# A change to a kernel

A Trainium2 kernel in raw Bass. Each change is traced through the code before it is run; then its result is given, and at the end why.

## The inputs

From the reference program:

~~~python
kernel_name = 'mk_conv_attn_hybrid_d2_conv_nchw256_r4_55dfe7'
~~~

The reference program's inputs, by name, type and shape:

~~~text
x: float32 [32, 64, 56, 56]
L0_conv_weight: float32 [64, 64, 3, 3]
L1_attn_W_q: float32 [64, 32]
L1_attn_W_k: float32 [64, 32]
L1_attn_W_v: float32 [64, 32]
L1_attn_W_o: float32 [32, 64]
L1_attn_b_o: float32 [64]
L1_ffn_Wr: float32 [64, 8]
L1_ffn_br: float32 [8]
L1_ffn_W1: float32 [8, 64, 64]
L1_ffn_b1: float32 [8, 64]
L1_ffn_g1: float32 [8, 64]
L1_ffn_be1: float32 [8, 64]
L1_ffn_m1: float32 [8, 64]
L1_ffn_v1: float32 [8, 64]
L1_ffn_W2: float32 [8, 64, 64]
L1_ffn_b2: float32 [8, 64]
L1_ffn_g2: float32 [8, 64]
L1_ffn_be2: float32 [8, 64]
L1_ffn_m2: float32 [8, 64]
L1_ffn_v2: float32 [8, 64]
L1_ffn_Wo: float32 [8, 64, 64]
L1_ffn_bo: float32 [8, 64]
~~~

## The kernel

This version passes the check below. Parts that the changes do not touch are left out, as marked.

~~~python
import numpy as np
import concourse.bass as bass
from concourse import mybir
from contextlib import ExitStack
F32, F32R = mybir.dt.float32, mybir.dt.float32r
ALU, ACT, AX = mybir.AluOpType, mybir.ActivationFunctionType, mybir.AxisListType
P = 128
C = 64
HW = 56
PAIRS = HW // 2
HALF = PAIRS * HW
S = 2 * HALF
U = 32
HID, EXP = 64, 8
EP = EXP // 2
CH = 4
CW = HALF // CH
CP = PAIRS // CH
QC = 8
QW = HALF // QC
KB = -(-S // P)
SP = KB * P
MC = 7
MW = S // MC
KS = 3 * U
MR = 4
NMR = -(-KB // MR)
AHEAD = 5
PADW = HW + 2
RB = -(-HALF // P)
RW = RB * P
SCALE = 1.0 / float(np.sqrt(U))
N_M0 = 4 * CH + AHEAD * MR * MC + AHEAD
N_M = 4 * CH + KB * MC + NMR
# ... lines 35 to 64 stand in the diff
    order += [(at + 1, "normalize", "moments", ()), (at + 5 + lag, "normalize", "pair", ()), (at + 8 + lag, "normalize", "shift", ())]
    order += [(at + 12 + 4 * r + lag, "normalize", "pad", (r,)) for r in range(CH)]
    at = CONV_AT
    for kind, q in (("conv", 0), ("mean", 0), ("conv", 1), ("var", 0), ("mean", 1), ("conv", 2), ("var", 1), ("mean", 2),
# ... lines 69 to 74 stand in the diff
    border = at + 12
    ahead = AHEAD * MR
    for b in range(KB):
        start, blocks, places, stage = (border, ahead, SLOT - 6 - border, "prepare") if b < ahead else (0.5, KB - ahead, border - 6, "attend")
        for m in range(MC):
            place = start + (b % ahead * MC + m) * places / (blocks * MC)
            order.append((place, stage, "max", (b, m)))
        if b % MR == MR - 1 or b == KB - 1:
            order.append((place + 1.3, stage, "blockmax", (b // MR,)))
            order.append((place + 2.6, stage, "negate", (b // MR,)))
            order.append((place + 4.2, stage, "row", (b // MR,)))
    return sorted(order, key=lambda entry: entry[0])
def rows_needed(c):
    return -(-(c + 1) * 2 * QW // (P * MR))
class Place:
    def __init__(self, slot, use, after):
        self.slot, self.use, self.after = slot, use, after
# ... lines 92 to 98 left out
    def count(self, per, n):
        return self.c * per + n if self.t is None else self.t * (2 * per) + (self.c * per + n)
    def number(self):
        return self.c if self.t is None else self.t * 2 + self.c
def wait(engine, semaphore, value):
    if not isinstance(value, int) or value > 0:
        engine.wait_ge(semaphore, value)
def wait_apart(engine, semaphore, value, passed):
    wait(engine, semaphore, value)
    engine.sem_inc(passed, 1)
ACT_LAG = 0.8
def walk(engine, images, lag, step):
    order = timeline(lag)
    def slot(normalize, prepare, attend, norms):
        stages = {"normalize": normalize, "prepare": prepare, "attend": attend, "norms": norms}
        uses, after = {}, {}
        for _, stage, kind, args in order:
            if stages[stage] is not None:
                if kind in ("proj", "max", "row"):
                    uses[kind, args] = len(uses)
                elif kind == "blockmax":
                    after[kind, args] = uses["max", (min(args[0] * MR + MR, KB) - 1, MC - 1)] + 1
                elif kind == "score" and args[1] == 0:
                    needed = rows_needed(args[0]) - 1
                    after[kind, args] = 0 if needed < AHEAD else uses["row", (needed,)] + 1
        at = attend if attend is not None else norms
        for _, stage, kind, args in order:
            if stages[stage] is not None:
                place = Place(None if attend is None and norms is None else at, uses.get((kind, args)), after.get((kind, args)))
                step(stage, kind, stages[stage], place, *args)
# ... lines 129 to 139 left out
def attention_phase(nc, images, x, conv_w, w_q, w_k, w_v, w_o, b_o, ident_in, block_in, pair_in, t2_dram, hi_dram, lo_dram, ident, feat):
    x_rows = x.rearrange("i c (r a) w -> i a c r w", a=2)
    x_flat = x.rearrange("i c h w -> i c (h w)")
    ctx = ExitStack()
    with ctx:
        def sb(name, shape, dt=F32):
            return ctx.enter_context(nc.sbuf_tensor(name, shape, dt))
        def sem(name):
            return ctx.enter_context(nc.semaphore(name))
# ... lines 149 to 161 stand in the diff
        pad = sb("pad", [P, HW + 2, PADW], F32R)
        stats, mv, mv2 = sb("stats", [P, MC, 6]), sb("mv", [P, 2]), sb("mv2", [P, 2])
        gm, gsq, gvar, gln, gs, gb = (sb(n, [P, 2]) for n in ("gm", "gsq", "gvar", "gln", "gs", "gb"))
        tres, xn = sb("tres", [P, HALF]), sb("xn", [P, HALF])
        sq, rstd = sb("sq", [P, 2, CW]), sb("rstd", [P, 2, CW])
# ... lines 167 to 176 stand in the diff
        xn2 = sb("xn2", [P, HALF])
        sq2, rstd2 = sb("sq2", [P, 2, CW]), sb("rstd2", [P, 2, CW])
        hi, lo = sb("hi", [P, HALF], F32R), sb("lo", [P, HALF], F32R)
        pb = [ctx.enter_context(nc.psum_tensor(f"bank{j}", [P, 512], F32)) for j in range(8)]
        s_bank, o_bank, m_bank, x0, x1 = pb[0:3], pb[3], pb[4:6], pb[6], pb[7]
        conv_loaded, loaded_w, weights_ready, setup = sem("conv_loaded"), sem("loaded_w"), sem("weights_ready"), sem("setup")
        signs_ready, conv_turned, fills_done = sem("signs_ready"), sem("conv_turned"), sem("fills_done")
        x_loaded, xpk_loaded = sem("x_loaded"), sem("xpk_loaded")
        dve_chain, pool_chain, dve_passed, pool_passed = sem("dve_chain"), sem("pool_chain"), sem("dve_passed"), sem("pool_passed")
        moments_ready, pair_done, gvar_ready, gln_ready, gs_ready, gb_ready = (
            sem(n) for n in ("moments_ready", "pair_done", "gvar_ready", "gln_ready", "gs_ready", "gb_ready"))
# ... lines 188 to 193 stand in the diff
        s_done, p_ready, o_done, o_saved, proj_done, t2_ready = (sem(n) for n in ("s_done", "p_ready", "o_done", "o_saved", "proj_done", "t2_ready"))
        mean2_done, cent2_ready, sq2_ready, var2_done, rln2_ready, rstd2_ready, xn2_ready, feat_ready, hi_ready, lo_ready = (
            sem(n) for n in ("mean2_done", "cent2_ready", "sq2_ready", "var2_done", "rln2_ready", "rstd2_ready", "xn2_ready", "feat_ready", "hi_ready", "lo_ready"))
        t2_stored, hi_stored, lo_stored = sem("t2_stored"), sem("hi_stored"), sem("lo_stored")
        def proj_cols(tile, part, q, n):
            if n < 2:
                return tile[part, 0:S].rearrange("p (c a i) -> p c a i", a=2, i=QW)[:, q * CW // QW:(q + 1) * CW // QW, n, :]
            return tile[part, (n - 2) * HALF + q * CW:(n - 2) * HALF + (q + 1) * CW]
        def piece(tile, q):
            return tile[:, q * CW:(q + 1) * CW]
        with nc.Block() as block1:
            @block1.sync
# ... lines 206 to 212 stand in the diff
                for h in range(2):
                    rows = slice(h * C, (h + 1) * C)
                    for r in range(4):
                        load(wq_st[rows, r, :], w_q)
                        load(wk_st[rows, r, :], w_k)
# ... lines 218 to 225 stand in the diff
                        sp.wait_ge(pad_hi, image.count(CH, 0))
                        sp.wait_ge(pad_lo, image.count(CH, 0))
                        sp.wait_ge(tres_ready, image.count(CH, 0))
                    src = x_flat[bass.ds(n, 1)].rearrange("i c n -> (i c) n")
                    for h in range(2):
                        sp.dma_start(xin[h * C:(h + 1) * C, :], src).then_inc(x_loaded, 16)
                    for h in range(2):
                        sp.dma_start(xpk[h * C:(h + 1) * C, :].rearrange("c (r w) -> c r w", w=HW),
                                     x_rows[bass.ds(n, 1), h].rearrange("i c r w -> (i c) r w")).then_inc(xpk_loaded, 16)
                def store(image):
                    n, par = image.number(), image.parity
                    def to(dram):
                        return dram[bass.ds(n, 1)].rearrange("i a c n -> (i a c) n")
                    sp.wait_ge(t2_ready, image.count(4 * QC, 4 * QC))
                    sp.dma_start(to(t2_dram), t2[:, par, :]).then_inc(t2_stored, 16)
                    sp.wait_ge(hi_ready, image.count(CH, CH))
                    sp.dma_start(to(hi_dram), hi[:].bitcast(F32)).then_inc(hi_stored, 16)
                    sp.wait_ge(lo_ready, image.count(CH, CH))
                    sp.dma_start(to(lo_dram), lo[:].bitcast(F32)).then_inc(lo_stored, 16)
# ... lines 245 to 251 left out
                with sp.Fori(0, loops) as t:
# ... lines 253 to 257 left out
                sp.wait_ge(t2_stored, 16 * images)
                sp.wait_ge(hi_stored, 16 * images)
                sp.wait_ge(lo_stored, 16 * images)
            @block1.gpsimd
            def _(gp):
                gp.memset(wo_st[:], 0.0).then_inc(fills_done, 1)
                gp.memset(den_st[:], 0.0)
                gp.memset(pad[:].bitcast(F32), 0.0)
                gp.memset(conv_st[:].bitcast(F32), 0.0)
# ... lines 267 to 279 stand in the diff
                    if kind == "pad":
                        r, = a
                        rows = slice(r * HW // CH, (r + 1) * HW // CH)
                        cols = slice(r * S // CH, (r + 1) * S // CH)
                        wait_apart(gp, pad_hi, im.count(CH, r + 1), pool_passed)
                        gp.tensor_scalar(xin[:, cols], xin[:, cols], gs[:, 0:1], gb[:, 0:1], ALU.mult, ALU.add).then_inc(pool_chain, 1)
                        gp.wait_ge(pool_chain, im.count(CH, 1 + r))
# ... lines 287 to 304 stand in the diff
                        gp.tensor_tensor(piece(lo, q), piece(xn2, q), piece(hi, q).bitcast(F32), ALU.subtract).then_inc(lo_ready, 1)
                walk(gp, images, ACT_LAG, step)
            @block1.vector
# ... lines 308 to 328 stand in the diff
                    dve.wait_ge(conv_turned, tap + 1)
                    v.tensor_copy(conv_st[:, dy, dx, 0:C], m_bank[tap % 2][:, 0:C])
                    v.tensor_copy(conv_st[:, dy + 1, dx, C:P], m_bank[tap % 2][:, 0:C]).then_inc(weights_ready, 1)
                def step(stage, kind, im, place, *a):
                    par = im.parity
                    if kind == "max":
                        b, m = a
                        dve.wait_ge(m_done, place.m(place.use + 1))
                        v.tensor_reduce(part_max[:, b, m:m + 1], m_bank[place.bank()][:, 0:MW], AX.X, ALU.max).then_inc(m_used, 1)
                    elif kind == "blockmax":
                        r, = a
                        blocks = slice(r * MR, min((r + 1) * MR, KB))
                        dve.wait_ge(m_used, place.m(place.after))
                        v.tensor_reduce(block_max[:, blocks], part_max[:, blocks, :], AX.X, ALU.max).then_inc(negmax_ready, 1)
                    elif kind == "negate":
                        r, = a
                        blocks = slice(r * MR, min((r + 1) * MR, KB))
                        dve.wait_ge(negmax_ready, im.count(2 * NMR, 2 * r + 1))
                        v.tensor_scalar(neg_max[:, KS + blocks.start:KS + blocks.stop], block_max[:, blocks], -1.0, None, ALU.mult).then_inc(negmax_ready, 1)
                    elif kind == "row":
                        r, = a
                        n0, n1 = r * MR * P, min((r + 1) * MR * P, S)
                        dve.wait_ge(m_done, place.m(place.use + 1))
                        v.tensor_copy(qs[par][KS:KS + 1, n0:n1], m_bank[place.bank()][KS:KS + 1, 0:n1 - n0]).then_inc(m_used, 1)
                    elif stage == "normalize":
                        if kind == "stats":
# ... lines 355 to 357 left out
                            v.bn_stats(stats[:, m, :], xin[:, m * MW:(m + 1) * MW]).then_inc(dve_chain, 1)
                        elif kind == "moments":
                            wait_apart(dve, dve_chain, im.count(MC + 4, 2 + MC), dve_passed)
                            v.bn_aggr(mv[:], stats[:]).then_inc(dve_chain, 1)
                            dve.wait_ge(dve_chain, im.count(MC + 4, 2 + MC + 1))
                            v.tensor_copy(mv2[:, 0:1], mv[:, 0:1])
                            v.scalar_tensor_tensor(mv2[:, 1:2], mv[:, 0:1], mv[:, 0:1], mv[:, 1:2], ALU.mult, ALU.add).then_inc(moments_ready, 1)
                        elif kind == "pair":
                            dve.wait_ge(pair_done, im.count(1, 1))
                            v.tensor_copy(gm[:], x0[:, 0:2]).then_inc(dve_chain, 1)
                            dve.wait_ge(dve_chain, im.count(MC + 4, 2 + MC + 2))
                            v.tensor_tensor(gsq[:, 0:1], gm[:, 0:1], gm[:, 0:1], ALU.mult).then_inc(dve_chain, 1)
                            dve.wait_ge(dve_chain, im.count(MC + 4, 2 + MC + 3))
                            v.tensor_tensor(gvar[:, 0:1], gm[:, 1:2], gsq[:, 0:1], ALU.subtract).then_inc(gvar_ready, 1)
                        elif kind == "shift":
                            dve.wait_ge(gs_ready, im.count(1, 1))
                            v.tensor_scalar(gsq[:, 1:2], gm[:, 0:1], -1.0, None, ALU.mult).then_inc(dve_chain, 1)
                            dve.wait_ge(dve_chain, im.count(MC + 4, 2 + MC + 4))
                            v.tensor_tensor(gb[:, 0:1], gsq[:, 1:2], gs[:, 0:1], ALU.mult).then_inc(gb_ready, 1)
                    elif stage == "prepare":
                        if kind == "conv":
# ... lines 379 to 382 left out
                            v.tensor_tensor(piece(tres, q), x0[:, 0:CW], piece(xpk, q), ALU.add).then_inc(tres_ready, 1)
                        elif kind == "mean":
                            q, = a
                            dve.wait_ge(mean_done, im.count(CH, q + 1))
                            v.tensor_tensor(piece(xn, q), piece(tres, q), x0[:, 0:CW], ALU.subtract).then_inc(cent_ready, 1)
                        elif kind == "proj":
                            q, n = a
                            which = (qs, ks)[n // 2][par]
                            part = slice(U, 2 * U) if n < 2 else slice(2 * U, 3 * U)
                            dst, src = proj_cols(which, part, q, n), m_bank[place.bank()][part, 0:CW]
                            if n < 2:
                                src = src.rearrange("p (c i) -> p c i", i=QW)
                            dve.wait_ge(part_hi, im.count(4 * CH, 4 * q + n + 1))
                            v.tensor_tensor(dst, src, dst.bitcast(F32), ALU.subtract).then_inc(m_used, 1)
                    elif kind == "project":
                        c, = a
                        dve.wait_ge(proj_done, im.count(QC, c + 1))
                        if c == 0 and im.c:
                            wait(dve, t2_stored, im.count(16, -16))
                    elif kind == "divide":
                        c, n = a
                        cols = slice(c * QW, (c + 1) * QW)
                        if n < 2:
                            half = slice(n * QW // 2, (n + 1) * QW // 2)
                            v.reciprocal(rden[:, half], x1[:, QW + half.start:QW + half.stop]).then_inc(t2_ready, 1)
                            return
                        dve.wait_ge(t2_ready, im.count(4 * QC, 4 * c + n))
                        if n == 2:
                            v.tensor_tensor(onorm[:], x1[:, 0:QW], rden[:], ALU.mult).then_inc(t2_ready, 1)
                        else:
                            v.scalar_tensor_tensor(t2[:, par, cols], onorm[:], bo_col[:, 0:1], base[:, par, cols], ALU.add, ALU.add).then_inc(t2_ready, 1)
                    elif stage == "norms" and kind == "mean":
                        q, = a
                        if q == 0:
                            wait(dve, lo_ready, im.count(CH, 0))
                        dve.wait_ge(mean2_done, im.count(CH, q + 1))
                        v.tensor_tensor(piece(xn2, q), piece(t2[:, par, :], q), x1[:, 0:CW], ALU.subtract).then_inc(cent2_ready, 1)
                walk(dve, images, DVE_LAG, step)
            @block1.scalar
            def _(act):
# ... lines 423 to 425 left out
                def step(stage, kind, im, place, *a):
                    par = im.parity
                    if stage == "normalize":
                        if kind == "pair":
# ... lines 430 to 432 left out
                            s.activation(gs[:, 0:1], gln[:, 0:1], ACT.Exp, scale=-0.5).then_inc(gs_ready, 1)
                        elif kind == "pad":
                            r, = a
                            if r == 0:
                                act.wait_ge(gb_ready, im.count(1, 1))
                                wait(act, conv_done, im.count(CH, 0))
                            rows = slice(1 + r * HW // CH, 1 + (r + 1) * HW // CH)
                            cols = slice(r * S // CH, (r + 1) * S // CH)
                            s.activation(pad[:, rows, 1:1 + HW], xin[:, cols].rearrange("c (h w) -> c h w", w=HW), ACT.Identity,
                                         bias=gb[:, 0:1], scale=gs[:, 0:1]).then_inc(pad_hi, 1)
                    elif stage == "prepare":
                        if kind == "mean":
# ... lines 445 to 447 left out
                        elif kind == "var":
# ... lines 449 to 452 left out
                            s.activation(rstd[:, q % 2, :], rstd[:, q % 2, :], ACT.Exp, scale=-0.5).then_inc(rstd_ready, 1)
                        elif kind == "proj":
                            q, n = a
                            src = m_bank[place.bank()][0:KS, 0:CW]
                            if n < 2:
                                src = src.rearrange("p (c i) -> p c i", i=QW)
                            act.wait_ge(m_done, place.m(place.use + 1))
                            s.activation(proj_cols((qs, ks)[n // 2][par], slice(0, KS), q, n), src, ACT.Copy).then_inc(part_hi, 1)
                        elif kind == "values":
                            n, = a
                            act.wait_ge(v_done, im.count(2, n + 1))
                            b0, b1 = (0, 13) if n == 0 else (13, KB - 1)
                            last = s.activation(vs[par][:, b0:b1, 0:U], x0[:, 0:(b1 - b0) * U].rearrange("p (b u) -> p b u", u=U), ACT.Copy)
                            if n == 1:
                                last = s.activation(vs[par][0:S - b1 * P, b1, 0:U], x0[0:S - b1 * P, (b1 - b0) * U:(b1 - b0 + 1) * U], ACT.Copy)
                            last.then_inc(v_ready, 1)
                    elif kind == "score":
# ... lines 470 to 481 stand in the diff
                            s.activation(sq2[:, q % 2, :], piece(xn2, q), ACT.Square).then_inc(sq2_ready, 1)
                        elif kind == "var":
                            act.wait_ge(var2_done, im.count(CH, q + 1))
                            s.activation(rstd2[:, q % 2, :], x1[:, 0:CW], ACT.Ln, bias=eps5[:]).then_inc(rln2_ready, 1)
                            act.wait_ge(rln2_ready, im.count(CH, q + 1))
                            s.activation(rstd2[:, q % 2, :], rstd2[:, q % 2, :], ACT.Exp, scale=-0.5).then_inc(rstd2_ready, 1)
                        elif kind == "hi":
                            act.wait_ge(xn2_ready, im.count(CH, q + 1))
                            if q == 0:
                                wait(act, hi_stored, im.count(16, 0))
                            s.activation(piece(hi, q), piece(xn2, q), ACT.Copy).then_inc(hi_ready, 1)
                walk(act, images, ACT_LAG, step)
# ... lines 494 to 500 stand in the diff
                        pe.wait_ge(weights_ready, tap - 1)
                    mm(m_bank[tap % 2][:, 0:C], conv_sign[:, tap, :, :].rearrange("o h i -> o (h i)"), ident[0:C, 0:C], start=True, stop=True).then_inc(conv_turned, 1)
                pe.wait_ge(weights_ready, 9)
                pe.wait_ge(setup, 1)
                def step(stage, kind, im, place, *a):
                    par = im.parity
                    if kind == "max":
# ... lines 508 to 510 left out
                        wait(pe, m_used, place.m(place.use - 1))
                        mm(m_bank[place.bank()][:, 0:MW], qs[par][0:KS, b * P:(b + 1) * P], ks[par][0:KS, m * MW:(m + 1) * MW], start=True, stop=True).then_inc(m_done, 1)
                    elif kind == "row":
                        r, = a
                        pe.wait_ge(negmax_ready, im.count(2 * NMR, 2 * r + 2))
                        wait(pe, m_used, place.m(place.use - 1))
                        for b in range(r * MR, min((r + 1) * MR, KB)):
                            last = mm(m_bank[place.bank()][0:KS + 1, b % MR * P:(b % MR + 1) * P], neg_max[:, b:b + KS + 1], ident_r[:], start=True, stop=True)
                        last.then_inc(m_done, 1)
                    elif kind == "score":
# ... lines 521 to 542 stand in the diff
                        pe.wait_ge(o_saved, im.count(QC, c + 1))
                        if c == 0:
                            wait(pe, rln2_ready, im.count(CH, 0))
                        else:
                            pe.wait_ge(t2_ready, im.count(4 * QC, 4 * c - 1))
                        for n, weights in enumerate((wo_st, den_st)):
# ... lines 549 to 555 stand in the diff
                                pe.wait_ge(t2_ready, im.count(4 * QC, 4 * QC))
                            elif q == 1:
                                pe.wait_ge(cent2_ready, im.count(CH, 1))
                            else:
                                pe.wait_ge(rln2_ready, im.count(CH, q - 1))
                            mm(x1[:, 0:CW], block[:], piece(t2[:, par, :], q), start=True, stop=True).then_inc(mean2_done, 1)
                        elif kind == "var":
# ... lines 563 to 567 left out
                            mm(x1[:, 0:CW], block[:], sq2[:, q % 2, :], start=True, stop=True).then_inc(var2_done, 1)
                    elif kind == "pair":
                        pe.wait_ge(moments_ready, im.count(1, 1))
                        wait(pe, v_ready, im.count(2, 0))
                        mm(x0[:, 0:2], pair[:], mv2[:], start=True, stop=True).then_inc(pair_done, 1)
                    elif kind == "conv":
# ... lines 574 to 579 left out
                        for r in range(4):
                            for dx in range(3):
                                top = 2 * CP * q + r
                                last = mm(x0[:, 0:CW].rearrange("p (r w) -> p r w", w=HW), conv_st[:, r, dx, :],
                                          pad[:, top:top + 2 * CP - 1:2, dx:dx + HW], start=r + dx == 0, stop=r + dx == 5)
                        last.then_inc(conv_done, 1)
                    elif kind == "mean":
# ... lines 587 to 590 left out
                        mm(x0[:, 0:CW], block[:], piece(tres, q), start=True, stop=True).then_inc(mean_done, 1)
                    elif kind == "var":
# ... lines 593 to 598 left out
                        mm(x0[:, 0:CW], block[:], sq[:, q % 2, :], start=True, stop=True).then_inc(var_done, 1)
                    elif kind == "proj":
# ... lines 601 to 603 left out
                        wait(pe, m_used, place.m(place.use - 1))
                        h, weights = n % 2, (wq_st, wk_st)[n // 2]
                        rows = slice(h * C, (h + 1) * C)
                        mm(m_bank[place.bank()][:, 0:CW], weights[rows].rearrange("p r u -> p (r u)"), xn[rows, q * CW:(q + 1) * CW], start=True, stop=True).then_inc(m_done, 1)
                    elif kind == "values":
# ... lines 609 to 614 left out
                        b0, b1 = (0, 13) if n == 0 else (13, KB)
                        for b in range(b0, b1):
                            at, end = b * P, min((b + 1) * P, S)
                            while at < end:
                                h, row = at // HALF, at % P
                                stop = min(end, (h + 1) * HALF, at + (P if row == 0 else 64 if row == 64 else 32))
                                last = mm(x0[row:row + stop - at, (b - b0) * U:(b - b0 + 1) * U], xn[h * C:(h + 1) * C, at - h * HALF:stop - h * HALF],
                                          wv_st[h * C:(h + 1) * C, :], start=True, stop=True)
                                at = stop
                        last.then_inc(v_done, 1)
# ... lines 625 to 627 left out
def expert_phase(nc, images, w_r, b_r, w1, b1, g1, be1, m1, v1, w2, b2, g2, be2, m2, v2, w3, b3, select_in,
# ... lines 629 to 632 left out
    with ctx:
        def sb(name, shape, dt=F32):
            return ctx.enter_context(nc.sbuf_tensor(name, shape, dt))
        def sem(name):
            return ctx.enter_context(nc.semaphore(name))
# ... lines 638 to 644 left out
        cols = {n: sb("col_" + n, [P, EP]) for n in ("b1", "g1", "be1", "m1", "v1", "b2", "g2", "be2", "m2", "v2")}
# ... lines 646 to 659 left out
        pb = [ctx.enter_context(nc.psum_tensor(f"ebank{j}", [P, 2, 512], F32)) for j in range(4)]
        bank1, bank2, bank3, bank4 = pb
        b_bank = (bank2, bank4)
        loaded, filled, cols_ready, row_ready, chain, w_ready = (sem(n) for n in ("loaded2", "filled2", "cols_ready", "rows_ready2", "chain2", "w_ready2"))
        c2_ready, b3_done, logits_done, shift_ready, powers_ready, gates_ready, turned, turn_saved = (
            sem(n) for n in ("c2_ready", "b3_done", "logits_done", "shift_ready", "powers_ready", "gates_ready", "turned", "turn_saved"))
        half_done = sem("half_done")
        gate_done, gate_saved, gate_passed = sem("gate_done"), sem("gate_saved"), sem("gate_passed")
        xs_loaded, res_loaded = ([sem(f"{n}{p}") for p in range(2)] for n in ("xs_loaded", "res_loaded"))
        a_done, c_done, res_ready, fin_ready, stored = ([sem(f"{n}{p}") for p in range(2)] for n in ("a_done", "c_done", "res_ready", "fin_ready", "stored"))
        a_half, h1_ready, b_done, h2_ready = (
            sem(n) for n in ("a_half", "h1_ready", "b_done", "h2_ready"))
        TURN_BANKS = -(-NB // 4)
        with nc.Block() as block2:
            @block2.sync
            def _(sp):
                def load(dst, src):
                    sp.dma_start(dst, src).then_inc(loaded, 16)
                load(select[:], select_in)
                for h in range(2):
                    load(w1f[h * C:(h + 1) * C, :].rearrange("d (e h) -> d e h", h=HID), w1.rearrange("e d h -> d e h"))
                    load(wr_sb[h * C:(h + 1) * C, :], w_r)
                    load(w3f[h * C:(h + 1) * C, :, :], rows_of(w3)[h])
                    for name, src in (("b1", b1), ("g1", g1), ("be1", be1), ("m1", m1), ("v1", v1), ("b2", b2), ("g2", g2), ("be2", be2), ("m2", m2), ("v2", v2)):
                        sp.dma_start(cols[name][h * C:(h + 1) * C, :], src.rearrange("(e a) h -> a h e", a=2)[h], allow_slow_non_contiguous=True).then_inc(loaded, 16)
                load(b3f[:], b3)
                load(br_row[:], b_r.partition_broadcast(P))
                load(g2row[:], g2.rearrange("e k -> (e k)").partition_broadcast(P))
                load(v2row[:], v2.rearrange("e k -> (e k)").partition_broadcast(P))
                sp.wait_ge(filled, 1)
                for h in range(2):
                    load(w2f[h * C:(h + 1) * C, :, h * HID:(h + 1) * HID], rows_of(w2)[h])
# ... lines 692 to 698 left out
            def _(act):
# ... lines 700 to 703 left out
                s.activation(tmp["l1"][:], cols["v1"][:], ACT.Ln, bias=eps3[:])
                s.activation(tmp["l2"][:], cols["v2"][:], ACT.Ln, bias=eps3[:])
                s.activation(r2row[:], v2row[:], ACT.Ln, bias=eps3[:]).then_inc(row_ready, 1)
                act.wait_ge(row_ready, 1)
                s.activation(tmp["r1"][:], tmp["l1"][:], ACT.Exp, scale=-0.5)
                s.activation(tmp["r2"][:], tmp["l2"][:], ACT.Exp, scale=-0.5)
                s.activation(s2row[:], r2row[:], ACT.Exp, scale=-0.5).then_inc(row_ready, 1)
                act.wait_ge(shift_ready, 1)
                s.activation(powers[:], shifted[:], ACT.Exp).then_inc(powers_ready, 1)
            @block2.vector
            def _(dve):
# ... lines 715 to 723 left out
                v.tensor_tensor(w1l[:], w1f[:], w1h[:].bitcast(F32), ALU.subtract)
                dve.wait_ge(row_ready, 2)
                for n in "12":
                    v.tensor_tensor(tmp["s" + n][:], cols["g" + n][:], tmp["r" + n][:], ALU.mult)
# ... lines 728 to 733 left out
                for e in range(EXP):
                    rows = slice((e % 2) * HID, (e % 2 + 1) * HID)
                    last = v.tensor_copy(c2_st[rows, e // 2, e:e + 1], tmp["c2"][rows, e // 2:e // 2 + 1])
                last.then_inc(c2_ready, 1)
# ... lines 738 to 744 left out
                v.tensor_tensor(shifted[:], logits[:], top[:].rearrange("p (b e) -> p b e", e=1).broadcast_to([P, NB, EXP]), ALU.subtract).then_inc(shift_ready, 1)
# ... lines 746 to 754 left out
            def _(pe):
                mm = nc.tensor.matmul
                pe.wait_ge(c2_ready, 1)
                for e in range(EP):
                    last = mm(bank4[0:EXP, 0, 0:C], c2_st[:, e, :], w3f[:, e, :], start=e == 0, stop=e == EP - 1)
                last.then_inc(b3_done, 1)
                for b in range(NB):
                    if b == RB:
                        last.then_inc(half_done, 1)
                        pe.wait_ge(half_done, 1)
                    rows = slice(b // RB * C, (b // RB + 1) * C)
                    at = b % RB * P
                    last = mm(bank4[:, 1, b * EXP:(b + 1) * EXP], feat[rows, at:at + P], wr_sb[rows, :], start=True, stop=True)
                last.then_inc(logits_done, 1)
                pe.wait_ge(gates_ready, 1)
                for n in range(TURN_BANKS):
                    if n >= 2:
                        pe.wait_ge(turn_saved, n - 1)
                    for b in range(4 * n, min(4 * n + 4, NB)):
                        last = mm(bank3[0:EXP, n % 2, b % 4 * P:(b % 4 + 1) * P], gates[:, b, :], ident[:], start=True, stop=True)
                    last.then_inc(turned, 1)
# ... lines 776 to 778 left out
            def count(self, per, n):
                return self.half * (CH * groups * per) + self.r * (groups * per) + self.g * per + n
            def block_count(self, per, n):
                return self.half * (CH * per) + self.r * per + n
        def turns(engine, prologue, body, drain=None):
            with engine.Fori(0, 2) as half:
                with engine.Fori(0, CH) as r:
# ... lines 786 to 790 left out
                    if drain is not None:
                        drain(Turn(half, r, groups))
        def part(dram, turn, j):
            return dram[bass.ds(turn.g * 4 + j, 1), bass.ds(turn.half, 1), :, bass.ds(turn.r * CW, CW)].rearrange("i a c n -> (i a c) n")
        with nc.Block() as block3:
# ... lines 796 to 864 left out
            def _(pe):
                mm = nc.tensor.matmul
# ... lines 867 to 871 left out
                def layer1(turn, n):
# ... lines 873 to 876 left out
                    for j in range(2):
                        mm(bank1[:, j, 0:CW], w1h[:, e * P:(e + 1) * P], xs[:, 2 * p + j, :], start=True, stop=False)
                        last = mm(bank1[:, j, 0:CW], w1l[:, e * P:(e + 1) * P], xs[:, 2 * p + j, :], start=False, stop=True)
                    last.then_inc(a_half, 1)
                def layer2(turn, n):
# ... lines 882 to 884 left out
                    for j in range(2):
                        last = mm(b_bank[n % 2][:, j, 0:CW], w2f[:, n % EP, :], h1[:, n % 2, j, :], start=True, stop=True)
# ... lines 887 to 889 left out
                def layer3(turn, n):
# ... lines 891 to 894 left out
                    for j in range(2):
                        last = mm(bank3[j * C:(j + 1) * C, p, 0:CW], w3f[:, e, :], h2[:, n % 2, j, :], start=e == 0, stop=e == EP - 1)
# ... lines 897 to 910 left out
def build(nc, images, x, conv_w, w_q, w_k, w_v, w_o, b_o, w_r, b_r, w1, b1, g1, be1, m1, v1,
# ... lines 912 to 915 left out
    with nc.sbuf_tensor("ident", [P, P], F32) as ident, nc.sbuf_tensor("feat", [P, RW], F32) as feat:
# ... lines 917 to 930 left out
def kernel(**inputs):
# ... lines 932 to 935 left out
    for name, a in [(n, inputs[n]) for n in INPUTS] + list(constants().items()):
        a = np.ascontiguousarray(a)
        arrays[f"in_{name}_dram"] = a
        args.append(nc.dram_tensor(f"in_{name}_dram", a.shape, F32, kind="ExternalInput").ap())
# ... lines 940 to 944 left out
~~~

## The check

Each version is built for the chip and then run in the instruction-level simulator with its race detector on. The run must end, and the outputs must be finite and agree with the reference within bounds. A version can fail by a data race, a semaphore race, a deadlock, NaN or inf, wrong values, a read of memory that it has not written, or a refusal by the build. The simulator fills memory that was never written with NaN and refuses most reads of bytes that still belong to an earlier tile. The race detector takes semaphore waits and drains, with what follows from them, as order. Queue order serves between TensorE's matmuls and transposes, except in the row-tile case below; on another engine it does not order a compute instruction's write after an earlier compute instruction's read, whatever the distance. It also counts as data races, when nothing orders them, two engines on one PSUM bank and 32-partition quadrant, reads included; two matmuls from different row tiles of one tiling mode into one bank and quadrant; and two Pool instructions in which different Q7 cores both read or both write the same 16 partitions, the cores being counted from each operand's start partition. A wait on an engine's compute instruction covers its earlier compute instructions. Most reads of SBUF or PSUM bytes last written under another tensor's name are refused, padding included.

## Change 1, to the kernel above

~~~diff
--- before.py
+++ after.py
@@ -35,30 +35,42 @@
 STEPS = KB + 1
 SLOT = QC * STEPS
 DVE_LAG = 0.3
-VALUE_AFTER = 3.1
+GROUP = 3
+ROUNDS = KB // GROUP
+HELD = 4
+THIRD = 2 * (-(-QW // GROUP))
+VALUE_AFTER = 6.1
+SUM_LAG = 1.3
+APPLY_LAG = 3
 PIECE_STEP = 3
 NORM_STEP = 2.5
 PROJ_STEP = 2
-PROJECT_AT = 4
+PROJECT_AT = 8
 DIVIDE_STEP = 1.4
-CONV_AT, NORMS_AT, STATS_AT = 3, 10, 85
+CONV_AT, NORMS_AT, STATS_AT = 3, 14, 85
 def timeline(lag):
     order = []
     for c in range(QC):
-        for k in range(0, KB, 2):
+        for k in range(KB):
             order.append((c * STEPS + k, "attend", "score", (c, k)))
-            if k + 1 < KB:
-                order.append((c * STEPS + k + 1, "attend", "score", (c, k + 1)))
-            order.append((c * STEPS + k + VALUE_AFTER, "attend", "value", (c, k)))
+        for r in range(ROUNDS):
+            last = c * STEPS + (GROUP * r + GROUP - 1 if r + 1 < ROUNDS else KB - 1)
+            order.append((last + SUM_LAG, "attend", "sum", (c, r)))
+            at, stage = last + VALUE_AFTER, "attend"
+            if at >= SLOT:
+                at, stage = at - SLOT, "norms"
+            order.append((at, stage, "value", (c, r)))
         end, stage = ((c + 1) * STEPS, "attend") if c + 1 < QC else (0, "norms")
-        order.append((end + 1.5, stage, "gather", (c,)))
+        order.append((at + 1.5, stage, "gather", (c,)))
         order.append((end + PROJECT_AT + lag, stage, "project", (c,)))
         order += [(end + PROJECT_AT + 1 + DIVIDE_STEP * n + lag, stage, "divide", (c, n)) for n in range(4)]
     at = NORMS_AT
     for kind, q in (("mean", 0), ("mean", 1), ("var", 0), ("mean", 2), ("var", 1), ("mean", 3), ("var", 2), ("var", 3)):
         order.append((at + lag, "norms", kind, (q,)))
         if kind == "var":
+            order.append((at + APPLY_LAG, "norms", "apply", (q,)))
             order.append((at + 5 + lag, "norms", "hi", (q,)))
+            order.append((at + 7, "norms", "low", (q,)))
         at += NORM_STEP
     order += [(STATS_AT + 2.5 * m, "normalize", "stats", (m,)) for m in range(MC)]
     at = STATS_AT + 2.5 * MC
@@ -69,6 +81,7 @@
                     ("conv", 3), ("var", 2), ("mean", 3), ("var", 3)):
         order.append((at + lag, "prepare", kind, (q,)))
         if kind == "var":
+            order.append((at + APPLY_LAG, "prepare", "apply", (q,)))
             order += [(at + 7 + PROJ_STEP * n, "prepare", "proj", (q, n)) for n in range(4)]
         at += PIECE_STEP
     order += [(at + 5 + 3 * n + lag, "prepare", "values", (n,)) for n in range(2)]
@@ -149,13 +162,11 @@
         block, pair = sb("block", [P, P]), sb("pair", [P, P])
         ident_r = sb("ident_r", [P, P], F32R)
         eps5 = sb("eps5", [P, 1])
-        conv_raw = sb("conv_raw", [C, C, 9])
-        conv_neg = sb("conv_neg", [C, C, 9])
-        conv_sign = sb("conv_sign", [C, 9, 2, C])
         conv_st = sb("conv_st", [P, 4, 3, P], F32R)
         wq_st, wk_st = sb("wq_st", [P, 4, U]), sb("wk_st", [P, 4, U])
         wv_st = sb("wv_st", [P, U])
         wo_st, den_st = sb("wo_st", [P, C]), sb("den_st", [P, C])
+        ones = sb("ones", [P, U])
         bo_col = sb("bo_col", [P, 1])
         xin = sb("xin", [P, S])
         xpk = sb("xpk", [P, HALF])
@@ -167,10 +178,18 @@
         base = sb("base", [P, 2, HALF])
         qs = [sb(f"qs{j}", [P, SP], F32R) for j in range(2)]
         ks = [sb(f"ks{j}", [P, SP], F32R) for j in range(2)]
-        vs = [sb(f"vs{j}", [P, KB, C]) for j in range(2)]
+        vs = [sb(f"vs{j}", [P, KB, U]) for j in range(2)]
         part_max, block_max = sb("part_max", [P, KB, MC]), sb("block_max", [P, NMR * MR])
         neg_max = sb("neg_max", [P, KS + NMR * MR], F32R)
-        probs = sb("probs", [P, 4, 2 * QW])
+        probs = sb("probs", [P, HELD * GROUP + 1, 2 * QW])
+        psum = sb("psum", [P, HELD, 2 * QW])
+        def part_of_probs(first, last, n):
+            return probs[0:C, first:last, :].rearrange("p s n -> p (s n)")[:, 0:n]
+        conv_raw = part_of_probs(0, 2, C * 9).rearrange("o (i t) -> o i t", t=9)
+        conv_neg = part_of_probs(2, 4, C * 9).rearrange("o (i t) -> o i t", t=9)
+        conv_sign = part_of_probs(4, 7, C * 18).rearrange("o (t h i) -> o t h i", t=9, h=2)
+        def slot_of(c, k):
+            return (c * ROUNDS + k // GROUP) % HELD * GROUP + k % GROUP if k + 1 < KB else HELD * GROUP
         osb = sb("osb", [P, 2, 2 * QW])
         rden, onorm = sb("rden", [P, QW]), sb("onorm", [P, QW])
         t2 = sb("t2", [P, 2, HALF])
@@ -188,6 +207,7 @@
         pad_hi, pad_lo = sem("pad_hi"), sem("pad_lo")
         conv_done, tres_ready, mean_done, cent_ready, sq_ready, var_done, rln_ready, rstd_ready, xn_ready, base_ready = (
             sem(n) for n in ("conv_done", "tres_ready", "mean_done", "cent_ready", "sq_ready", "var_done", "rln_ready", "rstd_ready", "xn_ready", "base_ready"))
+        sum_part, sum_ready = sem("sum_part"), sem("sum_ready")
         m_done, part_hi, m_used = sem("m_done"), sem("part_hi"), sem("m_used")
         v_done, v_ready = sem("v_done"), sem("v_ready")
         negmax_ready, row_done, row_ready = sem("negmax_ready"), sem("row_done"), sem("row_ready")
@@ -206,7 +226,7 @@
             def _(sp):
                 def load(dst, src):
                     sp.dma_start(dst, src).then_inc(loaded_w, 16)
-                sp.dma_start(conv_raw[:], conv_w.rearrange("o i a b -> o i (a b)")).then_inc(conv_loaded, 16)
+                sp.dma_start(conv_raw, conv_w.rearrange("o i a b -> o i (a b)")).then_inc(conv_loaded, 16)
                 load(ident[:], ident_in)
                 load(block[:], block_in)
                 load(pair[:], pair_in)
@@ -218,8 +238,8 @@
                     load(wv_st[rows, :], w_v)
                     load(bo_col[rows, :], b_o.rearrange("(c a) -> c a", a=1))
                 sp.wait_ge(fills_done, 1)
-                load(wo_st[0:U, :], w_o)
-                load(wo_st[C:C + U, :], w_o)
+                for j in range(GROUP):
+                    load(wo_st[j * U:(j + 1) * U, :], w_o)
                 def fetch(image):
                     n = image.number()
                     if image.c or image.t is not None:
@@ -267,13 +287,11 @@
                 gp.memset(eps5[:], 1e-5)
                 gp.memset(neg_max[:].bitcast(F32), 0.0)
                 gp.memset(feat[:], 0.0)
-                gp.memset(probs[:], 0.0)
                 for j in range(2):
                     gp.memset(qs[j][:].bitcast(F32), 0.0)
                     gp.memset(ks[j][:].bitcast(F32), 0.0)
-                    gp.memset(vs[j][:, :, 0:U], 0.0)
-                    gp.memset(vs[j][:, :, U + 1:C], 0.0)
-                    last = gp.memset(vs[j][:, :, U:U + 1], 1.0)
+                    gp.memset(vs[j][:], 0.0)
+                last = gp.memset(ones[:], 1.0)
                 last.then_inc(fills_done, 1)
                 gp.wait_ge(fills_done, 3)
                 def step(stage, kind, im, place, *a):
@@ -287,18 +305,37 @@
                         inner = pad[C:P, 1 + rows.start:1 + rows.stop, 1:1 + HW]
                         gp.tensor_tensor(inner, xin[C:P, cols].rearrange("c (h w) -> c h w", w=HW), inner.bitcast(F32), ALU.subtract).then_inc(pad_lo, 1)
                         gp.wait_ge(pad_lo, im.count(CH, r + 1))
-                    elif (stage, kind) == ("prepare", "var"):
+                    elif kind == "sum":
+                        c, r = a
+                        first, rounds = c * KB + GROUP * r, c * ROUNDS + r
+                        at = [slot_of(c, GROUP * r + j) for j in range(GROUP)]
+                        into = psum[:, rounds % (HELD), :]
+                        gp.wait_ge(p_ready, im.count(QC * KB, first + 2))
+                        gp.tensor_tensor(into, probs[:, at[0], :], probs[:, at[1], :], ALU.add).then_inc(sum_part, 1)
+                        gp.wait_ge(p_ready, im.count(QC * KB, first + 3))
+                        gp.wait_ge(sum_part, im.count(QC * (ROUNDS + 1), rounds + c + 1))
+                        add = gp.tensor_tensor(into, into, probs[:, at[2], :], ALU.add)
+                        if r + 1 == ROUNDS:
+                            add.then_inc(sum_part, 1)
+                            gp.wait_ge(p_ready, im.count(QC * KB, first + 4))
+                            gp.wait_ge(sum_part, im.count(QC * (ROUNDS + 1), rounds + c + 2))
+                            rest = slice(0, S - (KB - 1) * P)
+                            add = gp.tensor_tensor(into[rest], into[rest], probs[rest, slot_of(c, KB - 1), :], ALU.add)
+                        add.then_inc(sum_ready, 1)
+                    elif (stage, kind) == ("prepare", "apply"):
                         q, = a
                         gp.wait_ge(rstd_ready, im.count(CH, q + 1))
                         gp.tensor_tensor(piece(xn, q), piece(xn, q), rstd[:, q % 2, :], ALU.mult).then_inc(xn_ready, 1)
                         gp.wait_ge(xn_ready, im.count(CH, q + 1))
                         gp.tensor_tensor(piece(base[:, im.parity, :], q), piece(tres, q), piece(xn, q), ALU.add).then_inc(base_ready, 1)
-                    elif (stage, kind) == ("norms", "var"):
+                    elif (stage, kind) == ("norms", "apply"):
                         q, = a
                         gp.wait_ge(rstd2_ready, im.count(CH, q + 1))
                         gp.tensor_tensor(piece(xn2, q), piece(xn2, q), rstd2[:, q % 2, :], ALU.mult).then_inc(xn2_ready, 1)
                         gp.wait_ge(xn2_ready, im.count(CH, q + 1))
                         gp.tensor_tensor(piece(feat, q), piece(feat, q), piece(xn2, q), ALU.add).then_inc(feat_ready, 1)
+                    elif kind == "low":
+                        q, = a
                         gp.wait_ge(hi_ready, im.count(CH, q + 1))
                         if q == 0:
                             wait(gp, lo_stored, im.count(16, 0))
@@ -308,21 +345,20 @@
             def _(dve):
                 v = nc.vector
                 dve.wait_ge(fills_done, 2)
-                v.memset(den_st[U:U + 1, :], 1.0)
-                v.memset(den_st[C + U:C + U + 1, :], 1.0)
+                v.memset(den_st[GROUP * U:GROUP * U + 1, :], 1.0)
                 for j in range(2):
                     v.memset(ks[j][KS:KS + 1, 0:S].bitcast(F32), 1.0)
                     last = v.memset(vs[j][C:P, KB - 1, :], 0.0)
                 last.then_inc(fills_done, 1)
                 dve.wait_ge(conv_loaded, 16)
-                by_tap = conv_raw[:].rearrange("o i t -> o t i")
-                v.tensor_scalar(conv_neg[:], conv_raw[:], 0.0, None, ALU.is_lt).then_inc(dve_chain, 1)
-                v.tensor_scalar(conv_raw[:], conv_raw[:], 0.0, None, ALU.is_gt).then_inc(dve_chain, 1)
+                by_tap = conv_raw.rearrange("o i t -> o t i")
+                v.tensor_scalar(conv_neg, conv_raw, 0.0, None, ALU.is_lt).then_inc(dve_chain, 1)
+                v.tensor_scalar(conv_raw, conv_raw, 0.0, None, ALU.is_gt).then_inc(dve_chain, 1)
                 dve.wait_ge(dve_chain, 2)
                 for h in range(2):
-                    last = v.tensor_tensor(conv_sign[:, :, h, :], by_tap, conv_neg[:].rearrange("o i t -> o t i"), ALU.subtract)
+                    last = v.tensor_tensor(conv_sign[:, :, h, :], by_tap, conv_neg.rearrange("o i t -> o t i"), ALU.subtract)
                 last.then_inc(signs_ready, 1)
-                dve.wait_ge(loaded_w, 16 * (3 + 2 * 10 + 2))
+                dve.wait_ge(loaded_w, 16 * (3 + 2 * 10 + GROUP))
                 v.tensor_copy(ident_r[:], ident[:]).then_inc(setup, 1)
                 for tap in range(9):
                     dy, dx = tap // 3, tap % 3
@@ -470,12 +506,12 @@
                         c, k = a
                         n = c * KB + k
                         act.wait_ge(s_done, im.count(QC * KB, n + 1))
-                        s.activation(probs[:, n % 4, :], s_bank[n % 3][:, 0:2 * QW], ACT.Exp, scale=SCALE).then_inc(p_ready, 1)
+                        s.activation(probs[:, slot_of(c, k), :], s_bank[n % 3][:, 0:2 * QW], ACT.Exp, scale=SCALE).then_inc(p_ready, 1)
                     elif kind == "gather":
                         c, = a
                         act.wait_ge(o_done, im.count(QC, c + 1))
                         s.activation(osb[:, c % 2, :], o_bank[:, 0:2 * QW], ACT.Copy).then_inc(o_saved, 1)
-                    elif stage == "norms" and kind != "divide":
+                    elif stage == "norms" and kind in ("mean", "var", "hi"):
                         q, = a
                         if kind == "mean":
                             act.wait_ge(cent2_ready, im.count(CH, q + 1))
@@ -494,7 +530,7 @@
             @block1.tensor
             def _(pe):
                 mm = nc.tensor.matmul
-                pe.wait_ge(loaded_w, 16 * (3 + 2 * 10 + 2))
+                pe.wait_ge(loaded_w, 16 * (3 + 2 * 10 + GROUP))
                 pe.wait_ge(signs_ready, 1)
                 for tap in range(9):
                     if tap >= 2:
@@ -521,22 +557,23 @@
                         c, k = a
                         if k == 0:
                             wait(pe, m_used, place.m(place.after))
-                        if k % 2 and k >= 3:
-                            pe.wait_ge(p_ready, im.count(QC * KB, c * KB + k - 2))
+                        wait(pe, p_ready, im.count(QC * KB, c * KB + k - 2 if c or k > 1 else k - 1))
                         mm(s_bank[(c * KB + k) % 3][:, 0:2 * QW], ks[par][0:KS + 1, k * P:(k + 1) * P], qs[par][0:KS + 1, c * 2 * QW:(c + 1) * 2 * QW],
                            start=True, stop=True).then_inc(s_done, 1)
                     elif kind == "value":
-                        c, k = a
-                        if k == 0:
+                        c, r = a
+                        first, rounds = c * KB + GROUP * r, c * ROUNDS + r
+                        if r == 0:
                             wait(pe, o_saved, im.count(QC, c))
-                        pe.wait_ge(p_ready, im.count(QC * KB, c * KB + min(k + 2, KB)))
-                        for h in range(2):
-                            half = slice(h * C, (h + 1) * C)
-                            if k + 1 < KB:
-                                mm(o_bank[half, 0:2 * QW], vs[par][:, k + h, :], probs[:, (c * KB + k + h) % 4, :], start=k == 0, stop=False)
-                            else:
-                                last = mm(o_bank[half, h * QW:(h + 1) * QW], vs[par][:, k, :], probs[:, (c * KB + k) % 4, h * QW:(h + 1) * QW], start=False, stop=True)
-                        if k + 1 == KB:
+                        pe.wait_ge(sum_ready, im.count(QC * ROUNDS, rounds + 1))
+                        for n in range(GROUP):
+                            mm(o_bank[n * U:(n + 1) * U, 0:2 * QW], vs[par][:, GROUP * r + n, :], probs[:, slot_of(c, GROUP * r + n), :],
+                               start=r == 0, stop=False)
+                        last = mm(o_bank[GROUP * U:P, 0:2 * QW], ones[:], psum[:, rounds % (HELD), :], start=r == 0, stop=r + 1 == ROUNDS)
+                        if r + 1 == ROUNDS:
+                            for n in range(GROUP):
+                                cols = slice(n * THIRD, min((n + 1) * THIRD, 2 * QW))
+                                last = mm(o_bank[n * U:(n + 1) * U, cols], vs[par][:, KB - 1, :], probs[:, slot_of(c, KB - 1), cols], start=False, stop=True)
                             last.then_inc(o_done, 1)
                     elif kind == "project":
                         c, = a
@@ -549,7 +586,7 @@
                             for h in range(2):
                                 last = mm(x1[h * C:(h + 1) * C, n * QW:(n + 1) * QW], weights[:], osb[:, c % 2, h * QW:(h + 1) * QW], start=True, stop=True)
                         last.then_inc(proj_done, 1)
-                    elif stage == "norms" and kind != "divide":
+                    elif stage == "norms" and kind in ("mean", "var"):
                         q, = a
                         if kind == "mean":
                             if q == 0:
~~~

### Trace

1. Hunks in order.
 - Timeline: GROUP=3, ROUNDS=8, HELD=4, THIRD=132; new kinds "sum", "apply", "low"; "value" per round, partly in stage norms; PROJECT_AT 8, NORMS_AT 14.
 - SBUF: conv_raw/neg/sign become views of probs; ones and psum added; vs is U wide; probs has 13 slots.
 - Semaphores sum_part and sum_ready added.
 - Sync: the conv DMA goes to a view; three w_o loads.
 - Pool: fills changed, "sum" added, apply and low split.
 - Vector: den_st row 96, views.
 - Scalar: probs slot index, filter on norms kinds.
 - PE: waits and matmuls of score and value, filter on norms kinds.

2. Space. Removed: 2304+2304+4608 for conv, 6400 for vs. Added: 14112 probs, 6272 psum, 128 ones; net +4896. Full sum:
 - block, pair, ident_r, eps5 1540; conv_st 6144; wq/wk/wv/wo/den/ones/bo 1796; xin, xpk, pad 32272, reaching 41752.
 - Statistics 232; tres, xn 12544; sq, rstd 6272; base 12544; qs, ks 51200, reaching 124544.
 - vs 6400; maxima 1308; probs 20384; psum 6272; osb 3136; rden, onorm 1568; t2 12544, reaching 176156.
 - xn2, sq2, rstd2 12544; hi, lo 12544; ident, feat 7168: total 208412.

 The limit is about 208 KiB, so about 4,400 bytes remain, and padding of the small tensors takes a few hundred. It fits.

3. Views. conv_raw needs 576 of 784 elements (slots 0-1), conv_neg 576 of 784 (slots 2-3), conv_sign 1152 of 1176 (slots 4-6). All lie under the name probs and each is written before its read. Could an Exp overwrite them early? Exp waits s_done, whose matmul follows the nine turning matmuls on PE, which waited signs_ready. PE matmuls complete in program order per the Trainium skill's TensorE page. The removed `gp.memset(probs[:], 0.0)` would have raced the DMA; it is gone. Every slot is written on all 128 partitions by Exp before sum or value reads it.

4. Weights. wo_st rows 0-95 hold three copies of w_o, rows 96-127 zeros from the memset. den_st has row 96 = 1 only. `16 * (3 + 2 * 10 + GROUP)` counts 26 loads, matching 3+20+3. ones is filled before fills_done 2; Vector waits 2, and PE waits setup, so the first read is covered. vs[C:P, 24] is zeroed by Vector after Pool's memset.

5. Value arithmetic. Round r multiplies blocks 3r, 3r+1, 3r+2 into quadrants 0, 1, 2, and ones by psum into quadrant 3. r=0 starts each quadrant separately, so one start clears nothing of another: the PSUM page gives the zero region as bank × written quadrants. Block 24 is added with columns 0:132, 132:264, 264:392 in quadrants 0, 1, 2, and the three w_o copies sum them once each. The denominator takes only 64 rows of block 24, which is S-3072. Rows 64-127 of that probs block are finite (Exp of 0) and meet zero vs rows. Output start 96 is a column tile the skill lists. Numerically sound.

6. Pool sum counts. There are nine sum_part increments per chunk. c=0, r=0: wait 1. c=0, r=7: waits 8, then 9. c=1, r=0: rounds+c+1=10. c=7, r=7: 71, 72, which closes the per-image 72. p_ready waits: c=0, r=7 has first=21, waits 23, 24, 25. Each read-after-write of `into` is waited. The 64-partition add starts at 0, so cores match.

7. Slot reuse. Does Exp of round R+4 meet reads of round R? Exp waits s_done. Value of round r is at 3r+8.1, score of r+4 at 3r+12, so PE has issued the value, which waited sum_ready. Round 4 value at 20.1 against next chunk's 26; round 7 value at 26+4.1 against round 3 at 26+9; slot 12 is reused at 26+24. Across images 64 rounds % 4 = 0, and (7,6), (7,7) move to norms at 0.1 and 4.1, before scores 6 and 9. psum reuse closes by the same chain, through p_ready of first+2.

8. Score banks. n needs p_ready n-2 inside an image. Across images 200%3=2: n=0 takes bank 0, last used by 198, needing 199 = count -1; n=1 needs 200 = count 0; n=2 follows 197 and waits 200. The `c or k > 1 else k - 1` expression gives these. Would a looped image with c=0 wait on -1? The walk body is left out; the guard `if c == 0 and im.c` on t2_stored only makes sense if looped attend images have c≥1, so the printed lines show no failure.

9. o_bank and osb. Value (c,0) at 8.1 waits o_saved c; gather is at 5.6 after value (c-1,7) at 4.1. osb reuse: gather c waits o_done c, behind PE project c-2. vs reuse: the norms value at 4.1 precedes the values at 44 that rewrite the same parity.

10. x1. Project 7 is at 8, last divide at 13.5 on Vector, norms mean 0 at 14 on PE. Norms var 3 is at 31.5, its Ln at 32.3, and project 0 of the next image at 34 with a rln2_ready wait. Closed.

11. Cycles. PE now waits on Pool, whose queue holds pad, apply and low. Each Pool wait looks back: apply at+3 on Scalar at+0.8, low at+7 on hi at+5.8, pad on Scalar pad at the same place. PE's value waits on a sum 4.8 earlier. Scalar at T needs PE near T, which needs Pool at T-4 or earlier. No cycle.

12. apply/low split. rstd2[0] is rewritten at 29.8; Scalar's hi(0) at 24.8 waited xn2_ready. rstd2[1] at 32.3 follows hi(1) at 29.8. xn2 of the next image waits lo_ready, which is behind the feat adds. The prepare-side waits for rstd and tres are in left-out lines, unchanged; proj 0 at 19 precedes var 2 at 30.

13. Dispatch. "value" and "gather" in norms are caught by kind before the norms branch on PE; Scalar's norms filter excludes value, apply and low. Vector has no matching branch for the new kinds.

14. Weighing: no fault follows from the printed lines. The riskiest access is Exp overwriting a held probs slot, closed by value's `pe.wait_ge(sum_ready, ...)` ahead of the score that raises s_done. Remaining doubt lies in left-out waits and the narrow space margin. The forecast is a pass.

Verdict before the run: it passes the check (chance of passing: 80 in 100).

### Result

The version passed the check. It also gave the right result on a Trainium2 chip.

## Why change 1 passed

A near version failed with a data race:

~~~text
RaceCondition: Single-core race (core 0)
WRITE(probs) without proper synchronization with prior op READ(probs) which is Pool instruction #45, but this WRITE is only synchronized with Pool instructions through #40.
Prior Instruction I-296 :  PL TensorTensor wait:S[p_ready]>=2 out=[dt.float32@psum_set:[[1176, 128], [1, 392]]] in=[dt.float32@probs_set:[[3528, 128], [1, 392]], dt.float32@probs_set+392:[[3528, 128], [1, 392]]] op=AluOpType.add  update:S[sum_part]++1
[cut]
~~~

From that version to this one (the hunks that bear on the fault; 4 others are left out):

~~~diff
--- before.py
+++ after.py
@@ -38,5 +38,5 @@
 GROUP = 3
 ROUNDS = KB // GROUP
-SLOTS = 9
+HELD = 4
 THIRD = 2 * (-(-QW // GROUP))
 VALUE_AFTER = 6.1
@@ -185,6 +182,13 @@
         part_max, block_max = sb("part_max", [P, KB, MC]), sb("block_max", [P, NMR * MR])
         neg_max = sb("neg_max", [P, KS + NMR * MR], F32R)
-        probs = sb("probs", [P, SLOTS, 2 * QW])
-        psum = sb("psum", [P, SLOTS // GROUP, 2 * QW])
+        probs = sb("probs", [P, HELD * GROUP + 1, 2 * QW])
+        psum = sb("psum", [P, HELD, 2 * QW])
+        def part_of_probs(first, last, n):
+            return probs[0:C, first:last, :].rearrange("p s n -> p (s n)")[:, 0:n]
+        conv_raw = part_of_probs(0, 2, C * 9).rearrange("o (i t) -> o i t", t=9)
+        conv_neg = part_of_probs(2, 4, C * 9).rearrange("o (i t) -> o i t", t=9)
+        conv_sign = part_of_probs(4, 7, C * 18).rearrange("o (t h i) -> o t h i", t=9, h=2)
+        def slot_of(c, k):
+            return (c * ROUNDS + k // GROUP) % HELD * GROUP + k % GROUP if k + 1 < KB else HELD * GROUP
         osb = sb("osb", [P, 2, 2 * QW])
         rden, onorm = sb("rden", [P, QW]), sb("onorm", [P, QW])
@@ -306,6 +309,6 @@
                         c, r = a
                         first, rounds = c * KB + GROUP * r, c * ROUNDS + r
-                        at = [(first + j) % SLOTS for j in range(GROUP + 1)]
-                        into = psum[:, rounds % (SLOTS // GROUP), :]
+                        at = [slot_of(c, GROUP * r + j) for j in range(GROUP)]
+                        into = psum[:, rounds % (HELD), :]
                         gp.wait_ge(p_ready, im.count(QC * KB, first + 2))
                         gp.tensor_tensor(into, probs[:, at[0], :], probs[:, at[1], :], ALU.add).then_inc(sum_part, 1)
@@ -318,5 +321,5 @@
                             gp.wait_ge(sum_part, im.count(QC * (ROUNDS + 1), rounds + c + 2))
                             rest = slice(0, S - (KB - 1) * P)
-                            add = gp.tensor_tensor(into[rest], into[rest], probs[rest, at[3], :], ALU.add)
+                            add = gp.tensor_tensor(into[rest], into[rest], probs[rest, slot_of(c, KB - 1), :], ALU.add)
                         add.then_inc(sum_ready, 1)
                     elif (stage, kind) == ("prepare", "apply"):
@@ -504,5 +507,5 @@
                         n = c * KB + k
                         act.wait_ge(s_done, im.count(QC * KB, n + 1))
-                        s.activation(probs[:, n % 4, :], s_bank[n % 3][:, 0:2 * QW], ACT.Exp, scale=SCALE).then_inc(p_ready, 1)
+                        s.activation(probs[:, slot_of(c, k), :], s_bank[n % 3][:, 0:2 * QW], ACT.Exp, scale=SCALE).then_inc(p_ready, 1)
                     elif kind == "gather":
                         c, = a
@@ -555,5 +558,5 @@
                         if k == 0:
                             wait(pe, m_used, place.m(place.after))
-                        wait(pe, p_ready, im.count(QC * KB, c * KB + k - 2))
+                        wait(pe, p_ready, im.count(QC * KB, c * KB + k - 2 if c or k > 1 else k - 1))
                         mm(s_bank[(c * KB + k) % 3][:, 0:2 * QW], ks[par][0:KS + 1, k * P:(k + 1) * P], qs[par][0:KS + 1, c * 2 * QW:(c + 1) * 2 * QW],
                            start=True, stop=True).then_inc(s_done, 1)
@@ -565,11 +568,11 @@
                         pe.wait_ge(sum_ready, im.count(QC * ROUNDS, rounds + 1))
                         for n in range(GROUP):
-                            mm(o_bank[n * U:(n + 1) * U, 0:2 * QW], vs[par][:, GROUP * r + n, :], probs[:, (first + n) % SLOTS, :],
+                            mm(o_bank[n * U:(n + 1) * U, 0:2 * QW], vs[par][:, GROUP * r + n, :], probs[:, slot_of(c, GROUP * r + n), :],
                                start=r == 0, stop=False)
-                        last = mm(o_bank[GROUP * U:P, 0:2 * QW], ones[:], psum[:, rounds % (SLOTS // GROUP), :], start=r == 0, stop=r + 1 == ROUNDS)
+                        last = mm(o_bank[GROUP * U:P, 0:2 * QW], ones[:], psum[:, rounds % (HELD), :], start=r == 0, stop=r + 1 == ROUNDS)
                         if r + 1 == ROUNDS:
                             for n in range(GROUP):
                                 cols = slice(n * THIRD, min((n + 1) * THIRD, 2 * QW))
-                                last = mm(o_bank[n * U:(n + 1) * U, cols], vs[par][:, KB - 1, :], probs[:, (first + GROUP) % SLOTS, cols], start=False, stop=True)
+                                last = mm(o_bank[n * U:(n + 1) * U, cols], vs[par][:, KB - 1, :], probs[:, slot_of(c, KB - 1), cols], start=False, stop=True)
                             last.then_inc(o_done, 1)
                     elif kind == "project":
~~~

The easiest place to break is Scalar's Exp overwriting a `probs` slot that Pool or TensorE still reads. In this version writer and readers share one map. Exp writes `probs[:, slot_of(c, k), :]`, and sum and value read through `slot_of`.

Exp of a slot's next use waits on `s_done` of its score. TensorE queues that score behind the value of the round that held the slot, and the value waits `pe.wait_ge(sum_ready, ...)`. Round 0's value stands at 8.1 and the first score of round 4 at 12.

The near version had nine slots, as the stride 3528 = 9 × 392 in the message shows. Its readers counted modulo `SLOTS`, but its Exp still wrote `probs[:, n % 4, :]`. The message names the reader: the first sum of chunk 0, round 0, with `wait:S[p_ready]>=2`, reading slots 0 and 1. The writer is not named; likely it is Exp 4 into slot 0. Its score 4 waits only for `p_ready` 2 and precedes the value at 8.1, so nothing orders the write after the Pool read. The check's rule on unordered accesses decides it.

The near version's score wait, 198 for a later image's first score, was also short of the 199 that bank 0 needs. The message does not report that fault; `if c or k > 1 else k - 1` corrects it.

The trace in hindsight. The forecast was right. Step 7 decided it: round r+4's scores stand behind round r's value, which waits for the sum. It took for granted that Exp and its readers use the same slot map. That is true here and is exactly what the near version broke; step 1 only noted the index change.

Step 13 is false in one phrase: ""value" and "gather" in norms are caught by kind before the norms branch on PE". The printed TensorE step has no gather branch; only value is caught there, and gather is caught on Scalar. This is harmless.

The recounts in steps 2, 5, 6, 8 and 12 stand: 208412 bytes, 72 `sum_part` increments per image, waits of 199 and 200.

Steps 8 and 12 leaned partly on left-out lines. The result settles the space margin and those waits for this version.

To carry over. When a ring of buffer slots changes size, compare the slot index of the writer with that of every reader, then check that the wait behind the next write of each slot covers its last read.
